# A change to a kernel

A Trainium2 kernel in raw Bass. Each change is traced through the code before it is run; then its result is given, and at the end why.

## The inputs

The reference program's inputs, by name, type and shape:

~~~text
x: float32 [16, 256, 512]
ctx_1024: float32 [16, 256, 512]
g_xattn: float32 [1]
g_ffn: float32 [1]
L0_xattn_Wq: float32 [512, 512]
L0_xattn_Wkv: float32 [512, 1024]
L0_ffn_gate_w: float32 [512, 8]
L0_ffn_gate_b: float32 [8]
L0_ffn_w1: float32 [8, 512, 512]
L0_ffn_b1: float32 [8, 512]
L0_ffn_w2: float32 [8, 512, 512]
L0_ffn_b2: float32 [8, 512]
L0_ffn_w3: float32 [8, 512, 512]
L0_ffn_b3: float32 [8, 512]
~~~

## The kernel

This version passes the check below. Parts that the changes do not touch are left out, as marked.

~~~python
from contextlib import ExitStack
import numpy as np
import concourse.bass as bass
from concourse import mybir
F32 = mybir.dt.float32
F32R = mybir.dt.float32r
I32 = mybir.dt.int32
U32 = mybir.dt.uint32
BF16 = mybir.dt.bfloat16
ALU = mybir.AluOpType
ACT = mybir.ActivationFunctionType
AX_X = mybir.AxisListType.X
P = 128
B, S, D, E = 16, 256, 512, 8
TOK = B * S
TOPK = 2
DC = D // P
RC = S // P
TILE = 352
# ... lines 20 to 24 left out
NT = (TOK * TOPK + E * (TILE - 1)) // TILE
REGION = TILES_MAX * TILE
NSLOT = E * REGION
GLO = 32
EPS = 1e-5
SCALE = 1.0 / float(np.sqrt(D))
def need(eng, sem, value):
    if not isinstance(value, int) or value > 0:
        eng.wait_ge(sem, value)
# ... lines 34 to 47 left out
QB = 32
# ... lines 49 to 52 left out
KNOWN = B - 4
EARLY = 8
# ... lines 55 to 67 left out
    for left in range(AHEAD, 0, -1):
# ... lines 69 to 71 left out
def flamingo_block(nc, x, x_t, ctx_t, g_xattn, g_ffn, wq_t, wk_t, wv, gate_w, gate_b,
# ... lines 73 to 77 left out
    rows_dram = nc.dram_tensor("rows_dram", (TILE, D), F32).ap()
# ... lines 79 to 81 left out
    with ExitStack() as ctx:
        def sem(name):
            return ctx.enter_context(nc.semaphore(name))
        def alloc(stack, name, shape, dt):
            return stack.enter_context(nc.sbuf_tensor(name, shape, dt))
# ... lines 87 to 92 left out
        tg_ffn = alloc(ctx, "tg_ffn", [P, 1], F32)
# ... lines 94 to 108 left out
        tile_onehot = alloc(ctx, "tile_onehot", [P, E, NT], F32)
        part = alloc(ctx, "part", [P, DC], F32)
        v_add = alloc(ctx, "v_add", [P, E, DC], F32)
        v_sum = alloc(ctx, "v_sum", [P, E, DC], F32)
# ... lines 113 to 190 left out
        with ExitStack() as ph:
# ... lines 192 to 198 left out
            wb = alloc(ph, "wb", [P, TILE, 2], F32)
# ... lines 200 to 207 left out
            bias = [alloc(ph, f"bias{n}", [P, DC], F32) for n in range(3)]
            idx = alloc(ph, "idx", [P, TH, 2], U32)
            nb3 = alloc(ph, "nb3", [P, DC], F32)
            wsum = alloc(ph, "wsum", [P, 1], F32)
            acc = alloc(ph, "acc", [P, DC], F32)
            h_hi1 = alloc(ph, "h_hi1", [P, DC, TILE], F32R)
            h_lo1 = alloc(ph, "h_lo1", [P, DC, TILE], F32R)
            bias_last = alloc(ph, "bias_last", [P, DC], F32)
            nb3_last = alloc(ph, "nb3_last", [P, DC], F32)
            wsum_last = alloc(ph, "wsum_last", [P, 1], F32)
            acc_last = alloc(ph, "acc_last", [P, DC], F32)
            part_last = alloc(ph, "part_last", [P, DC], F32)
# ... lines 220 to 222 left out
            h_hi, h_lo = [h_hi0, h_hi1], [h_lo0, h_lo1]
            w_hi, w_lo = [w_hi0, w_hi1, w_hi2], [w_lo0, w_lo1, w_lo2]
        with ExitStack() as ph:
            vs_rest = alloc(ph, "vs_rest", [P, DC, E], F32)
            v3 = alloc(ph, "v3", [P, DC, 3, E], BF16)
            v_rows = alloc(ph, "v_rows", [P, 2, D], F32)
            v24 = alloc(ph, "v24", [3 * E, D], BF16)
        bank = [ctx.enter_context(nc.psum_tensor(f"bank{n}", [P, 512], F32)) for n in range(8)]
# ... lines 231 to 236 left out
        def layer_banks(n, m):
            first = {(0, 0): (0, 1, 2, 6), (0, 1): (4, 5, 6, 0), (1, 0): (0, 1, 2, 3),
                     (2, 0): (4, 5, 6, 0), (1, 1): (1, 2, 3, 7)}
            own = (0, 1, 2, 3) if n == 1 else (4, 5, 6, 7)
            return [bank[b] for b in (first.get((n, m), own) if isinstance(m, int) else own)]
        def row_banks(m):
            first = {0: (1, 2, 0), 1: (4, 5, 3), 2: (1, 2, 3)}
            return [bank[b] for b in (first.get(m, (0, 1, 2)) if isinstance(m, int) else (0, 1, 2))]
        first_qa = [bank[0], bank[1], bank[2], bank[7]]
        def gate_banks(m):
            return [bank[4], bank[5]] if isinstance(m, int) and m == B - 1 else bG
# ... lines 248 to 250 left out
        R_PROB = bR[:, 256:256 + RC * E]
# ... lines 252 to 284 left out
        v_acc = sem("v_acc")
# ... lines 286 to 289 left out
        w_los = [sem(f"w_los{n}") for n in range(3)]
# ... lines 291 to 294 left out
        l_done = [sem(f"l_done{n}") for n in range(3)]
        relu_done = [sem(f"relu_done{n}") for n in range(2)]
        h_his = [sem(f"h_his{n}") for n in range(2)]
        h_los = [sem(f"h_los{n}") for n in range(2)]
        bn_step, gate_step = sem("bn_step"), sem("gate_step")
        gate_low_done = sem("gate_low_done")
# ... lines 301 to 306 stand in the diff
        NTOP, NSTEP = 6, 9
        NEARLY, NTAB = 11, 17
        waited = {name: sem(f"waited_{name}") for name in ("sp", "act", "pool", "dve", "pe")}
        def buf(m, parity):
            return m - KNOWN + 1 if isinstance(m, int) and m > KNOWN else parity
        def sends_by_end(n):
# ... lines 313 to 326 stand in the diff
            return n - pool_rows(n)
        def wait_alone(eng, name):
            eng.sem_inc(waited[name], 1)
        def tiles_in_use(eng):
            eng.wait_ge(table_step, NTAB)
# ... lines 332 to 338 left out
        def _(sp):
# ... lines 340 to 345 left out
            sp.dma_start(g_raw[:, 0:1], g_xattn.rearrange("(a n) -> a n", a=1).broadcast_to([P, 1])).then_inc(s_small, 16)
            sp.dma_start(g_raw[:, 1:2], g_ffn.rearrange("(a n) -> a n", a=1).broadcast_to([P, 1])).then_inc(s_small, 16)
# ... lines 348 to 355 left out
            def store_xn2(m):
                need(sp, xn2_ready, RC * (m + 1))
                sp.dma_start(xn2_v[bass.ds(m, 1)].rearrange("a p c d -> p a c d"),
                             xn2[:].rearrange("p (a c) d -> p a c d", a=1)).then_inc(xn2_out, 16)
            def load_gate_rows(m):
                need(sp, xn2_out, 16 * (m + 1))
                need(sp, gt_ready, m)
                for q in range(NQ):
                    rows = xn2_dram[bass.ds(m * S, S), q * P:(q + 1) * P].rearrange("(g b) d -> b g d", b=QB)
                    sp.dma_start(gate_rows[q * QB:(q + 1) * QB], rows).then_inc(gate_rows_in, 16)
            def batch(b, parity):
                if exists(b + 1, B) and not (isinstance(b, int) and b + 1 == 0):
                    need(sp, c_los, b + 1)
                    sp.dma_start(c_raw[:], ctx_t[b + 1] if isinstance(b, int) else
                                 ctx_t[bass.ds(b + 1, 1)].rearrange("a p c s -> (a p) c s")).then_inc(c_in, 16)
                if exists(b + 3, B):
# ... lines 372 to 375 left out
                    sp.dma_start(x_all[:, bass.ds(b + 3, 1)], x_v[bass.ds(b + 3, 1)].rearrange("a p c d -> p a c d")
# ... lines 377 to 379 left out
                if exists(b + 2, B) and not (isinstance(b, int) and b + 2 == 0):
                    need(sp, xt_los, b + 2)
                    sp.dma_start(xt_raw[:], x_t[b + 2] if isinstance(b, int) else
                                 x_t[bass.ds(b + 2, 1)].rearrange("a p c s -> (a p) c s")).then_inc(xt_in, 16)
# ... lines 384 to 387 left out
            def load_w(n, m):
# ... lines 389 to 391 left out
                def load():
# ... lines 393 to 395 left out
                    else:
                        for q in range(NQ):
                            rows = w_dram[0][bass.ds(e, 1), :, q].rearrange("a (i k) d -> i (a k) d", k=DC)
                            sp.dma_start(w_raw[0][q * QB:(q + 1) * QB], rows).then_inc(w_in[0], 16)
# ... lines 400 to 470 left out
            def load_quarters(m):
# ... lines 472 to 475 left out
                for q in range(NQ):
                    rows = rows_dram[:, q * P:(q + 1) * P].rearrange("(g b) d -> b g d", b=QB)
# ... lines 478 to 501 left out
            tiles = tiles_in_use(sp)
# ... lines 503 to 512 left out
        def _(pool):
# ... lines 514 to 529 left out
            def inverse_deviation(mv, rn, done, m):
                wait_alone(pool, "pool")
                pool.tensor_scalar(rn[:, 0, :], mv[:, :, 1], EPS, None, ALU.add).then_inc(done, 1)
                pool.wait_ge(done, 4 * m + 1)
                pool.tensor_tensor(rn[:, 1, :], rn[:, 0, :], mhalf[:], ALU.pow).then_inc(done, 1)
                pool.wait_ge(done, 4 * m + 2)
                wait_alone(pool, "pool")
            def norm1_scale(m):
# ... lines 538 to 540 left out
                pool.tensor_scalar(rn1[:, 2, :], rn1[:, 1, :], SCALE, None, ALU.mult).then_inc(ln1_small, 1)
                pool.tensor_scalar(rn1[:, 3, :], rn1[:, 1, :], -SCALE, None, ALU.mult).then_inc(ln1_small, 1)
            def norm2_scale(m):
# ... lines 544 to 546 left out
                pool.tensor_scalar(rn2[:, 2, :], mv2[:, :, 0], -1.0, None, ALU.mult).then_inc(ln2_small, 1)
                pool.wait_ge(ln2_small, 4 * m + 3)
                pool.tensor_tensor(rn2[:, 3, :], rn2[:, 2, :], rn2[:, 1, :], ALU.mult).then_inc(ln2_small, 1)
            def context_low(m):
                need(pool, c_his, m + 1)
                pool.tensor_tensor(c_lo[:], c_raw[:], c_hi[:].bitcast(F32), ALU.subtract).then_inc(c_los, 1)
# ... lines 553 to 574 left out
            def gather(m):
# ... lines 576 to 583 left out
                rows = xn2_dram[0:KNOWN * S] if isinstance(m, int) and m < EARLY else xn2_dram
                for c, (_, n) in enumerate(CHUNKS):
                    pool.indirect_dma_start(xg[0:n, c], None, rows,
                                            bass.IndirectOffsetOnAxis(ap=idx[0:n, c, 0:1], axis=0)
                                            ).then_inc(gathered, 16)
            def h_low(n, m):
# ... lines 590 to 592 left out
                for k in range(2):
                    pool.wait_ge(h_his[n], 2 * m + k + 1)
                    pool.tensor_tensor(h_lo[n][:, 2 * k:2 * k + 2], h[:, 2 * k:2 * k + 2],
                                       h_hi[n][:, 2 * k:2 * k + 2].bitcast(F32), ALU.subtract).then_inc(h_los[n], 1)
            for n in range(DC):
                pool.wait_ge(s_wk_hi, n + 1)
                pool.tensor_tensor(wk_lo[:, n], wk_raw[:, n], wk_hi[:, n].bitcast(F32), ALU.subtract
# ... lines 600 to 610 left out
            h_low(1, 1)
            h_low(0, 2)
            gather(4)
            def tile(j, left):
                if has_tile(3, left):
                    gather(j + 3)
# ... lines 617 to 627 stand in the diff
                need(act, nbias_ready, 2 * (m + 1))
                need(act, tp_done, m)
                for c in range(RC):
                    act.activation(pexp[:, c], bS[:, c * S:(c + 1) * S], ACT.Exp, bias=nbias[:, c:c + 1],
                                   scale=rn1[:, 2, c:c + 1], accum_out=ssum[:, c:c + 1]).then_inc(exp_done, 1)
            def xt_high(m):
                act.wait_ge(xt_in, 16 * (m + 1))
                need(act, qa_done, 2 * m)
                act.activation(by_row(xt_hi), by_token(xt_raw), ACT.Copy).then_inc(xt_his, 1)
            def v_high(m):
                need(act, pv_done, 2 * m)
                for k in range(RC):
                    need(act, v_done, 2 * m + k + 1)
                    act.activation(v_hi[:, k], bV[k][:], ACT.Copy).then_inc(v_his, 1)
            def context_high(m):
                need(act, c_in, 16 * (m + 1))
                need(act, v_done, 2 * m)
                act.activation(c_hi[:], c_raw[:], ACT.Copy).then_inc(c_his, 1)
            def pt_high(m):
                need(act, tp_done, m + 1)
                act.activation(pt_hi[:], bS[:].rearrange("p (c s) -> p c s", c=RC), ACT.Copy).then_inc(pt_his, 1)
            def gt_high_late(m):
                need(act, gate_done, m)
                act.wait_ge(gt_ready, m + 1)
                act.activation(gt_hi[:], gt_raw[:], ACT.Copy).then_inc(gt_his, 2)
            def gt_high(m):
                need(act, gate_done, m)
                for k in range(2):
                    need(act, tg_done, 2 * (m - GATE_BLOCKS) + k + 1)
                    act.activation(gt_hi[:, 2 * k:2 * k + 2], gate_banks(m)[k][:].rearrange("p (c s) -> p c s", c=2),
                                   ACT.Copy).then_inc(gt_his, 1)
            def qa_high(m):
                need(act, sc_done, m)
                if isinstance(m, int) and m == 0:
                    for n in range(DC):
                        act.wait_ge(qa_done, n // 2 + 1)
                        copied = act.activation(qa_hi[:, n], first_qa[n][:, 0:S], ACT.Copy)
# ... lines 665 to 667 left out
                for k in range(2):
                    need(act, qa_done, 2 * m + k + 1)
                    act.activation(qa_hi[:, 2 * k:2 * k + 2], bQ[k][:].rearrange("p (c s) -> p c s", c=2),
                                   ACT.Copy).then_inc(qa_his, 1)
            def gate_low(m):
                act.wait_ge(gate_done, m + 1)
                act.activation(logit_low[:], R_LOGIT_LOW, ACT.Identity, bias=gb[:, 0:1]).then_inc(gate_low_done, 1)
            def gate_exp(m):
                need(act, gmax_ready, m + 1)
                act.activation(R_LOGIT, logit[:], ACT.Exp, bias=gmax[:, 0:1], accum_out=gsum[:, 0:1]
# ... lines 678 to 735 left out
            def split_last_w(m):
                act.wait_ge(w_in[2], W_IN[2] * (m + 1))
                act.wait_ge(l_done[0], 2 * (m + 1))
                act.activation(w_hi[0][:], w_raw[2][:], ACT.Copy).then_inc(w_his[2], 1)
            def last_relu(m):
                act.wait_ge(b_in[1], 16 * (m + 1))
                act.wait_ge(l_done[0], 2 * (m + 1))
                for k in range(2):
                    act.wait_ge(l_done[1], 2 * m + k + 1)
                    act.wait_ge(h_los[0], 2 * m + k + 1)
                    for oc in range(2 * k, 2 * k + 2):
                        act.activation(h[:, oc], layer_banks(1, m)[oc][:, 0:TILE], ACT.Relu,
                                       bias=bias[1][:, oc:oc + 1]).then_inc(relu_done[1], 1)
                    act.wait_ge(relu_done[1], DC * m + 2 * k + 2)
                    act.activation(et_hi[:, 2 * k:2 * k + 2], h[:, 2 * k:2 * k + 2], ACT.Copy).then_inc(h_his[1], 1)
            def split_w(n, m):
                act.wait_ge(w_in[n], W_IN[n] * (m + 1))
                need(act, l_done[n], 2 * m)
                act.activation(w_hi[n][:], w_raw[n][:], ACT.Copy).then_inc(w_his[n], 1)
# ... lines 755 to 758 left out
            def relu_half(n, m, k):
                act.wait_ge(l_done[n], 2 * m + k + 1)
# ... lines 761 to 764 left out
                for oc in range(2 * k, 2 * k + 2):
                    act.activation(h[:, oc], layer_banks(n, m)[oc][:, 0:TILE], ACT.Relu,
                                   bias=bias[n][:, oc:oc + 1]).then_inc(relu_done[n], 1)
# ... lines 768 to 770 left out
                act.wait_ge(relu_done[n], DC * m + 2 * k + 2)
                act.activation(h_hi[n][:, 2 * k:2 * k + 2], h[:, 2 * k:2 * k + 2], ACT.Copy).then_inc(h_his[n], 1)
# ... lines 773 to 776 left out
            def et_high(m, chunks=range(TH)):
                need(act, l_done[0], 2 * m)
                if not isinstance(m, int):
                    act.wait_ge(et_ready, m - BY_BLOCKS + 1)
                    act.activation(et_hi[:], et[:], ACT.Copy).then_inc(et_his, TH)
                    return
                for c in chunks:
                    a, n = CHUNKS[c]
                    act.wait_ge(te_done, TH * m + c + 1)
                    act.activation(et_hi[:, :, a:a + n], row_banks(m)[c][:, 0:DC * n].rearrange("p (c s) -> p c s", c=DC),
                                   ACT.Copy).then_inc(et_his, 1)
# ... lines 788 to 814 left out
            def tile(j, left):
                if left == 1:
                    split_last_w(j)
                    last_relu(j)
                elif has_tile(0, left):
                    split_w(2, j)
                    relu(1, j)
                if has_tile(1, left):
                    split_w(1, j + 1)
                    relu(0, j + 1)
                if has_tile(2, left):
                    split_w(0, j + 2)
                    et_high(j + 2)
            tile(1, AHEAD + 1)
            tile_pipeline(act, tile, tiles_in_use(act))
            def v_half(k):
# ... lines 831 to 843 stand in the diff
        def _(dve):
            dve.wait_ge(s_iota, 6)
            dve.wait_ge(s_pool_const, 5)
            dve.tensor_copy(ident_half[:], ident[:]).then_inc(s_half, 1)
            dve.tensor_copy(tri_half[:], tri[:]).then_inc(s_half, 1)
            dve.tensor_copy(iota_e[:], iota_i[:]).then_inc(s_conv, 1)
            dve.tensor_copy(ebase[:], ebase_i[:]).then_inc(s_conv, 1)
            dve.tensor_copy(jidx[:], jidx_i[:]).then_inc(s_conv, 1)
            dve.tensor_copy(base[:, 0], ebase_i[:]).then_inc(s_conv, 1)
            dve.tensor_scalar(thr[:], jidx_i[:, 0:TILES_MAX], float(TILE), None, ALU.mult).then_inc(s_conv, 1)
            dve.memset(gw[:].bitcast(F32), 0.0).then_inc(s_gw_zero, 1)
            dve.memset(v_sum[:], 0.0).then_inc(v_step, 1)
            dve.wait_ge(v_step, 1)
            dve.wait_ge(s_conv, 5)
            for n, less in enumerate((TILE, 1)):
                dve.scalar_tensor_tensor(out=thr_e[:, n], in0=thr[:].unsqueeze(1).broadcast_to([P, E, TILES_MAX]),
                                         scalar=float(less), in1=ebase[:].unsqueeze(2).broadcast_to([P, E, TILES_MAX]),
                                         op0=ALU.add, op1=ALU.add).then_inc(s_conv, 1)
            dve.tensor_scalar(first_row[:], jidx[:], float(TILE), None, ALU.mult).then_inc(s_conv, 1)
            dve.wait_ge(s_conv, 8)
            def stats(src_batch, st, mv, done, step_sem_base):
                wait_alone(dve, "dve")
                for c in range(RC):
                    dve.bn_stats(st[:, c], x_all[:, bass.ds(src_batch, 1), c].rearrange("p a d -> p (a d)")
# ... lines 868 to 870 left out
                for c in range(RC):
                    dve.bn_aggr(mv[:, c], st[:, c]).then_inc(done, 1)
            def low(dst, src, hi, done):
                dve.tensor_tensor(dst, src, hi.bitcast(F32), ALU.subtract).then_inc(done, 1)
            def two(bk):
                return bk[:].rearrange("p (c s) -> p c s", c=2)
            def exp_bias(m):
# ... lines 878 to 882 left out
                dve.tensor_tensor(nbias[:], smax[:], rn1[:, 3, :], ALU.mult).then_inc(nbias_ready, 1)
# ... lines 884 to 902 left out
            def gt_low_late(m):
                dve.wait_ge(gt_his, 2 * (m + 1))
                dve.tensor_tensor(gt_lo[:], gt_raw[:], gt_hi[:].bitcast(F32), ALU.subtract).then_inc(gt_los, 2)
# ... lines 906 to 909 left out
            def slots(m, parity):
                k = buf(m, parity)
                dve.wait_ge(rank_done, m + 1)
                dve.tensor_copy(ind24[:, bass.ds(m * S, S)], R_IND).then_inc(slot_step, 1)
                dve.tensor_tensor(base[:, 1], base[:, 0], R_TOT[:, 0:E], ALU.add).then_inc(slot_step, 1)
                dve.wait_ge(slot_step, NSTEP * m + 2)
                dve.tensor_tensor(full[:].rearrange("p c e -> p (c e)"), R_RANK,
                                  base[:].rearrange("p c e -> p (c e)"), ALU.add).then_inc(slot_step, 1)
                dve.wait_ge(slot_step, NSTEP * m + 3)
                dve.tensor_tensor(base[:, 0], base[:, 1], R_TOT[:, E:2 * E], ALU.add).then_inc(slot_step, 1)
# ... lines 920 to 922 left out
                dve.tensor_reduce(pos[:], prod[:], AX_X, ALU.add).then_inc(slot_step, 1)
# ... lines 924 to 1046 left out
            def write_table(do, first, n):
                rows = slice(first, first + n)
# ... lines 1049 to 1079 left out
            def wq_minus_mean(n):
                dve.wait_ge(s_wq_in[n], 16)
                dve.tensor_reduce(wq_mean[:, n, 0:1], wq_raw[:, n], AX_X, ALU.add).then_inc(s_wq_sum, 1)
                dve.wait_ge(s_wq_sum, n + 1)
                dve.tensor_scalar(wq_mean[:, n, 1:2], wq_mean[:, n, 0:1], -1.0 / D, None, ALU.mult).then_inc(s_wq_mean, 1)
# ... lines 1085 to 1100 left out
            def w_low(n, m):
                dve.wait_ge(w_his[n], m + 1)
                low(w_lo[n][:], w_raw[n][:], w_hi[n][:], w_los[n])
            def first_w_low(n, k):
                dve.wait_ge(w_first_hi if (n, k) == (0, 0) else w_his[n], 1)
                low(w_lo[n][:, 2 * k:2 * k + 2], w_raw[n][:, 2 * k:2 * k + 2], w_hi[n][:, 2 * k:2 * k + 2],
                    w_first_lo if k == 0 else w_los[n])
            def last_w_low(m):
                dve.wait_ge(w_his[2], m + 1)
                dve.wait_ge(l_done[0], 2 * (m + 1))
                low(w_lo[0][:], w_raw[2][:], w_hi[0][:], w_los[2])
            def last_h_rest(m):
                for k in range(2):
                    dve.wait_ge(h_his[1], 2 * m + k + 1)
                    low(et_lo[:, 2 * k:2 * k + 2], h[:, 2 * k:2 * k + 2], et_hi[:, 2 * k:2 * k + 2], h_los[1])
# ... lines 1116 to 1120 left out
            def et_low(m, chunks=range(TH)):
                if not isinstance(m, int):
                    dve.wait_ge(et_his, TH * (m + 1))
                    dve.tensor_tensor(et_lo[:], et[:], et_hi[:].bitcast(F32), ALU.subtract).then_inc(et_los, TH)
# ... lines 1125 to 1130 left out
            def h_rest(n, m, halves=range(2)):
                for k in halves:
                    dve.wait_ge(h_his[n], 2 * m + k + 1)
                    low(h_lo[n][:, 2 * k:2 * k + 2], h[:, 2 * k:2 * k + 2], h_hi[n][:, 2 * k:2 * k + 2], h_los[n])
            def weights_of(m):
                dve.wait_ge(b_in[2], 16 * (m + 1))
                dve.wait_ge(wb_in, 16 * (m + 1))
                dve.tensor_scalar(nb3[:], bias[2][:], -1.0, None, ALU.mult).then_inc(wsum_step, 1)
                dve.tensor_reduce(wsum[:], wb[:, :, 1], AX_X, ALU.add).then_inc(wsum_step, 1)
            def weights_of_last(m):
                dve.wait_ge(last_bias_in, 16)
                dve.wait_ge(last_wb_in, 16)
                dve.tensor_scalar(nb3_last[:], bias_last[:], -1.0, None, ALU.mult).then_inc(wsum_step, 1)
                dve.tensor_reduce(wsum_last[:], wb_last[:, :, 1], AX_X, ALU.add).then_inc(wsum_step, 1)
                dve.wait_ge(wsum_step, 2 * m + 2)
            def weighted(z, oc, nb, w, total):
                dve.scalar_tensor_tensor(out=z, in0=z, scalar=nb[:, oc:oc + 1], in1=w[:, :, 1], op0=ALU.max, op1=ALU.mult,
                                         accum_out=total[:, oc:oc + 1]).then_inc(tail_small, 1)
            def add_to_v(m, out, b, ws, total, cols, begun):
                need(dve, v_acc, 2 * begun)
                dve.scalar_tensor_tensor(out=out[:, cols], in0=b[:, cols], scalar=ws[:, 0:1], in1=total[:, cols],
                                         op0=ALU.mult, op1=ALU.add).then_inc(part_done, 1)
                dve.wait_ge(part_done, begun + 1)
                n = cols.stop - cols.start
                dve.tensor_tensor(v_add[:, :, cols], out[:, cols].unsqueeze(1).broadcast_to([P, E, n]),
                                  tile_onehot[:, :, bass.ds(m, 1)].broadcast_to([P, E, n]), ALU.mult
# ... lines 1157 to 1171 stand in the diff
            slots(B - 3, (B - 3) % 2)
            v_low(B - 1)
            pt_low(B - 1)
            gt_low(B - 2)
            et_low(0, range(2))
            first_w_low(0, 0)
# ... lines 1178 to 1198 left out
            weighted_sum(0)
            w_low(2, 1)
            full_table()
            w_low(1, 2)
            et_low(3)
            w_low(0, 3)
            weights_of(1)
# ... lines 1206 to 1214 stand in the diff
                    h_rest(1, j)
                if has_tile(1, left):
                    w_low(1, j + 1)
                    h_rest(0, j + 1)
                if has_tile(2, left):
                    if not isinstance(j, int):
                        transpose_blocks(j + 2)
                weights_of(j)
# ... lines 1223 to 1279 stand in the diff
            def split_product(out_ap, left, right, done=None):
                n = len(left[0])
                for i in range(n):
                    lh, ll, rh, rl = left[0][i], left[1][i], right[0][i], right[1][i]
                    pe.matmul(out_ap, lh, rh, start=(i == 0), stop=False)
                    pe.matmul(out_ap, lh, rl, start=False, stop=False)
                    last = pe.matmul(out_ap, ll, rh, start=False, stop=(i == n - 1))
                if done is not None:
                    last.then_inc(done, 1)
            def cols(hi, lo, a, width):
                return ([hi[:, c, a:a + width] for c in range(hi.shape[1])],
                        [lo[:, c, a:a + width] for c in range(lo.shape[1])])
            def transpose_rows(src, banks, done):
                for dc in range(DC):
                    for c in range(RC):
                        last = pe.transpose(banks[dc // 2][:, (dc % 2) * S + c * P:(dc % 2) * S + (c + 1) * P],
                                            src[:, c, dc::DC], ident[:])
                    if dc % 2 == 1:
                        last.then_inc(done, 1)
# ... lines 1299 to 1302 left out
            for c in range(DC):
# ... lines 1304 to 1309 left out
                for n in range(DC):
                    rows = slice(n * P, (n + 1) * P)
                    pe.matmul(bA[n][:], wq_hi[:, c, rows], wk_lo[:, c], start=False, stop=False)
                    last = pe.matmul(bA[n][:], wq_lo[:, c, rows], wk_hi[:, c], start=False, stop=(c == DC - 1))
                    if c == DC - 1:
                        last.then_inc(a_mm, 1)
            pe.wait_ge(s_pool_const, 5)
            pe.wait_ge(s_half, 2)
            def scores(m):
# ... lines 1319 to 1321 left out
                for c in range(RC):
                    split_product(bS[:, c * S:(c + 1) * S], cols(qa_hi, qa_lo, c * P, P), cols(c_hi, c_lo, 0, S),
                                  sc_done if c == RC - 1 else None)
            def values(m, c):
# ... lines 1326 to 1329 left out
                split_product(bV[c][:], cols(c_hi, c_lo, c * P, P), cols(wv_hi, wv_lo, 0, D), v_done)
            def values_with_ranks(m, c, ranked):
                need(pe, x2_done, 2 * m)
                for i in range(DC):
# ... lines 1334 to 1338 left out
                    last = pe.matmul(bV[c][:], cl, wv_hi[:, i], start=False, stop=(i == DC - 1))
                last.then_inc(v_done, 1)
            def ranks(m):
# ... lines 1342 to 1345 left out
                for c in range(RC):
                    last = pe.matmul(bR[0:3 * E, c * P:(c + 1) * P], ind3[:, c].rearrange("p r e -> p (r e)"),
                                     ident_half[:], start=True, stop=True)
                last.then_inc(rank_done, 1)
            def pt_transposes(m):
                need(pe, exp_done, RC * (m + 1))
                for k in range(RC):
                    for c in range(RC):
                        last = pe.transpose(bS[:, k * S + c * P:k * S + (c + 1) * P],
                                            pexp[:, c, k * P:(k + 1) * P], ident[:])
                last.then_inc(tp_done, 1)
# ... lines 1357 to 1362 left out
            def x_times_a(m, between=None):
                need(pe, xt_los, m + 1)
                if isinstance(m, int) and m == 0:
                    for c in range(DC):
                        pe.wait_ge(a_los, c + 1)
                        for n in range(DC):
                            rows = slice(n * P, (n + 1) * P)
# ... lines 1370 to 1372 left out
                            last = pe.matmul(out, a_lo[:, c, rows], xt_hi[:, c], start=False, stop=(c == DC - 1))
# ... lines 1374 to 1382 left out
            def gate_logits(m):
# ... lines 1384 to 1390 left out
                for i in range(1, DC):
                    last = pe.matmul(bR[0:GLO + E, 0:S], gw[:, i], gt_hi[:, i], start=False, stop=(i == DC - 1))
# ... lines 1393 to 1400 left out
            def gate_transposes(m):
                need(pe, probs_ready, m + 1)
                wait_alone(pe, "pe")
                for c in range(RC):
                    rows = slice(c, None, RC) if by_dve(m) else slice(c * P, (c + 1) * P)
                    last = pe.transpose(R_PROB[:, c * E:(c + 1) * E], probs[:, rows], ident[0:E, 0:E])
# ... lines 1407 to 1447 left out
            def layer1_first():
                need(pe, et_los, TH)
                for k in range(2):
                    pe.wait_ge(w_first_lo if k == 0 else w_los[0], 1)
                    for oc in range(2):
                        z = layer_banks(0, 0)[oc][:, 0:TILE]
                        rows = slice(oc * P, (oc + 1) * P)
                        for i in range(2 * k, 2 * k + 2):
                            pe.matmul(z, w_hi[0][:, i, rows], et_hi[:, i], start=(i == 0), stop=False)
                            pe.matmul(z, w_hi[0][:, i, rows], et_lo[:, i], start=False, stop=False)
                            last = pe.matmul(z, w_lo[0][:, i, rows], et_hi[:, i], start=False, stop=(i == DC - 1))
# ... lines 1459 to 1472 left out
            def layer2_first():
                for k in range(2):
                    pe.wait_ge(w_first_lo if k == 0 else w_los[1], 2 - k)
                    need(pe, h_los[0], k + 1)
                    for oc in range(2):
                        z = layer_banks(1, 0)[oc][:, 0:TILE]
                        rows = slice(oc * P, (oc + 1) * P)
                        for i in range(2 * k, 2 * k + 2):
                            pe.matmul(z, w_hi[1][:, i, rows], h_hi[0][:, i], start=(i == 0), stop=False)
                            pe.matmul(z, w_hi[1][:, i, rows], h_lo[0][:, i], start=False, stop=False)
                            last = pe.matmul(z, w_lo[1][:, i, rows], h_hi[0][:, i], start=False, stop=(i == DC - 1))
                last.then_inc(l_done[1], 1)
# ... lines 1485 to 1495 left out
            def layer3_half(m, k):
                need(pe, w_los[2], m + 1)
                need(pe, h_los[1], 2 * (m + 1))
                need(pe, relu_done[0], DC * (m + 1) + (3 if k == 0 and isinstance(m, int) and m == 0 else 2 + 2 * k))
                layer_half(2, m, k)
            def layer3_piece(out, oc, chunks, w3, src):
                rows = slice(oc * P, (oc + 1) * P)
                z = out[:, 0:TILE]
                for i in chunks:
                    pe.matmul(z, w3[0][:, i, rows], src[0][:, i], start=(i == 0), stop=False)
                    pe.matmul(z, w3[0][:, i, rows], src[1][:, i], start=False, stop=False)
                    last = pe.matmul(z, w3[1][:, i, rows], src[0][:, i], start=False, stop=(i == DC - 1))
                if chunks[-1] == DC - 1:
                    last.then_inc(last_done, 1)
            def row_transposes(m, chunks=range(TH)):
                need(pe, gathered, 16 * TH * (m + 1))
                for c in chunks:
# ... lines 1513 to 1518 left out
                    elif isinstance(m, int) and m == 2:
                        need(pe, relu_done[1], 2 + c)
                    else:
                        need(pe, relu_done[1], DC * (m - 2) + c + 1)
                    for dc in range(DC):
                        last = pe.transpose(row_banks(m)[c][:, dc * n:(dc + 1) * n], xg[0:n, c, dc::DC],
                                            ident[0:n, 0:n])
                    last.then_inc(te_done, 1)
# ... lines 1527 to 1544 left out
            gate_logits(B - 1)
            layer1_half(1, 0)
            layer1_half(1, 1)
            gate_transposes(B - 1)
            row_transposes(2)
            layer3_half(0, 0)
# ... lines 1551 to 1556 stand in the diff
                if has_tile(1, left):
                    layer1_half(j + 1, 0)
# ... lines 1559 to 1567 stand in the diff
            tiles = tiles_in_use(pe)
            tile_pipeline(pe, tile, tiles)
            last = tiles - 1
# ... lines 1571 to 1579 stand in the diff
                for n in numbers:
                    pe.wait_ge(v24_ready, n // B + 1)
                    if n >= 4 and by_pool(n - 4):
                        pe.wait_ge(res_copied, pool_rows(n - 3))
                    elif n >= 4:
                        pe.wait_ge(res_dve, dve_rows(n - 3))
                    k = n // B
                    for c in range(RC):
                        r = (n % B) * RC + c
# ... lines 1589 to 1613 stand in the diff
    lead = a.shape[:-2]
    a = a.reshape(*lead, a.shape[-2] // P, P, a.shape[-1])
    return np.ascontiguousarray(np.swapaxes(a, -3, -2))
def kernel(x, ctx_1024, g_xattn, g_ffn, L0_xattn_Wq, L0_xattn_Wkv, L0_ffn_gate_w, L0_ffn_gate_b,
           L0_ffn_w1, L0_ffn_b1, L0_ffn_w2, L0_ffn_b2, L0_ffn_w3, L0_ffn_b3):
    import concourse.bacc as _bacc
# ... lines 1620 to 1642 left out
    xn2_dram = nc.dram_tensor("xn2_dram", (TOK, D), F32).ap()
# ... lines 1644 to 1648 left out
~~~

## The check

Each version is built for the chip and then run in the instruction-level simulator with its race detector on. The run must end, and the outputs must be finite and agree with the reference within bounds. A version can fail by a data race, a semaphore race, a deadlock, NaN or inf, wrong values, a read of memory that it has not written, or a refusal by the build. The simulator fills memory that was never written with NaN and refuses most reads of bytes that still belong to an earlier tile. The race detector takes semaphore waits and drains, with what follows from them, as order. Queue order serves between TensorE's matmuls and transposes, except in the row-tile case below; on another engine it does not order a compute instruction's write after an earlier compute instruction's read, whatever the distance. It also counts as data races, when nothing orders them, two engines on one PSUM bank and 32-partition quadrant, reads included; two matmuls from different row tiles of one tiling mode into one bank and quadrant; and two Pool instructions in which different Q7 cores both read or both write the same 16 partitions, the cores being counted from each operand's start partition. A wait on an engine's compute instruction covers its earlier compute instructions. Most reads of SBUF or PSUM bytes last written under another tensor's name are refused, padding included.

## Change 1, to the kernel above

~~~diff
--- before.py
+++ after.py
@@ -301,6 +301,7 @@
         tail_small, wsum_step, part_done = sem("tail_small"), sem("wsum_step"), sem("part_done")
         v_step, vt_done, v24_ready = sem("v_step"), sem("vt_done"), sem("v24_ready")
         last_done = sem("last_done")
+        v_pool = sem("v_pool")
         last_bias_in, last_wb_in = sem("last_bias_in"), sem("last_wb_in")
         o_done, out_sent = sem("o_done"), sem("out_sent")
         res_dve, res_copied, res_pool = sem("res_dve"), sem("res_copied"), sem("res_pool")
@@ -313,14 +314,15 @@
             return sum(1 for m in range(B) if buf(m, m % 2) == n)
         UNITS = 2 * B
         LAST_SUM = 12
-        unit_banks = [bank[n] for n in (4, 5, 6, 0)]
+        V_POOL = 13
+        unit_banks = [bank[n] for n in (4, 0, 5, 6)]
         def unit_rows(n):
             k = n // B
             return x_all[:, n % B, :, k * D // 2:(k + 1) * D // 2]
         def unit_sum(n):
             return unit_banks[n % 4][:].rearrange("p (c d) -> p c d", c=RC)
         def by_pool(n):
-            return n % 4 == 3
+            return n in (2, 5, 8) or (n > B and n % 3 == 2)
         def pool_rows(n):
             return sum(1 for i in range(n) if by_pool(i))
         def dve_rows(n):
@@ -617,11 +619,52 @@
             tiles = tiles_in_use(pool)
             pool.wait_ge(xn2_out, 16 * B)
             tile_pipeline(pool, tile, tiles)
-            for n in filter(by_pool, range(UNITS)):
-                pool.wait_ge(res_copied, pool_rows(n + 1))
-                rows = unit_rows(n)
-                pool.tensor_tensor(rows, v_rows[:, (n // 4) % 2].rearrange("p (c d) -> p c d", c=RC), rows, ALU.add
-                                   ).then_inc(res_pool, 1)
+            def add_units(units):
+                for n in filter(by_pool, units):
+                    pool.wait_ge(res_copied, pool_rows(n + 1))
+                    rows = unit_rows(n)
+                    pool.tensor_tensor(rows, v_rows[:, pool_rows(n) % 2].rearrange("p (c d) -> p c d", c=RC), rows, ALU.add
+                                       ).then_inc(res_pool, 1)
+            half = slice(2, DC)
+            v_half = v_sum[:, :, half]
+            v_turn = v_half.rearrange("p e c -> p c e")
+            def by_expert(t):
+                return t[:, half].unsqueeze(1).broadcast_to([P, E, 2])
+            def of_tile(m):
+                return tile_onehot[:, :, bass.ds(m, 1)].broadcast_to([P, E, 2])
+            def second_half():
+                pool.wait_ge(v_acc, 2 * tiles)
+                wait_alone(pool, "pool")
+                pool.tensor_scalar(part[:, half], bias[2][:, half], wsum[:, 0:1], None, ALU.mult).then_inc(v_pool, 1)
+                pool.tensor_scalar(part_last[:, half], bias_last[:, half], wsum_last[:, 0:1], None, ALU.mult
+                                   ).then_inc(v_pool, 1)
+                pool.wait_ge(v_pool, 2)
+                pool.wait_ge(tail_small, DC * (tiles - 2) + 6)
+                pool.tensor_tensor(part[:, half], part[:, half], acc[:, half], ALU.add).then_inc(v_pool, 1)
+                pool.wait_ge(v_pool, 3)
+                pool.tensor_tensor(v_add[:, :, half], by_expert(part), of_tile(tiles - 2), ALU.mult).then_inc(v_pool, 1)
+                pool.wait_ge(v_pool, 4)
+                pool.tensor_tensor(v_half, v_half, v_add[:, :, half], ALU.add).then_inc(v_pool, 1)
+                pool.wait_ge(tail_small, DC * tiles)
+                pool.tensor_tensor(part_last[:, half], part_last[:, half], acc_last[:, half], ALU.add).then_inc(v_pool, 1)
+                pool.wait_ge(v_pool, 6)
+                pool.tensor_tensor(v_add[:, :, half], by_expert(part_last), of_tile(tiles - 1), ALU.mult
+                                   ).then_inc(v_pool, 1)
+                pool.wait_ge(v_pool, 7)
+                pool.tensor_tensor(v_half, v_half, v_add[:, :, half], ALU.add).then_inc(v_pool, 1)
+                pool.wait_ge(v_pool, 8)
+                pool.tensor_scalar(vs_rest[:, half], v_turn, tg_ffn[:, 0:1], None, ALU.mult).then_inc(v_pool, 1)
+                pool.wait_ge(v_pool, 9)
+                pool.tensor_copy(v3[:, half, 0], vs_rest[:, half]).then_inc(v_pool, 1)
+                pool.wait_ge(v_pool, 10)
+                pool.tensor_tensor(vs_rest[:, half], vs_rest[:, half], v3[:, half, 0], ALU.subtract).then_inc(v_pool, 1)
+                pool.wait_ge(v_pool, 11)
+                pool.tensor_copy(v3[:, half, 1], vs_rest[:, half]).then_inc(v_pool, 1)
+                pool.wait_ge(v_pool, 12)
+                pool.tensor_tensor(v3[:, half, 2], vs_rest[:, half], v3[:, half, 1], ALU.subtract).then_inc(v_pool, 1)
+            add_units(range(B))
+            second_half()
+            add_units(range(B, UNITS))
         @block.scalar
         def _(act):
             def exp(m):
@@ -831,13 +874,13 @@
                 act.wait_ge(vt_done, k + 1)
                 if k == 1:
                     act.wait_ge(o_done, B)
-                act.activation(v24[:, k * D // 2:(k + 1) * D // 2], bank[k][0:3 * E, 0:D // 2], ACT.Copy
+                act.activation(v24[:, k * D // 2:(k + 1) * D // 2], bank[1][0:3 * E, k * D // 2:(k + 1) * D // 2], ACT.Copy
                                ).then_inc(v24_ready, 1)
             v_half(0)
             for n in filter(by_pool, range(UNITS)):
                 act.wait_ge(o_done, n + 1)
                 need(act, res_pool, pool_rows(n) - 1)
-                act.activation(v_rows[:, (n // 4) % 2], unit_banks[n % 4][:], ACT.Copy).then_inc(res_copied, 1)
+                act.activation(v_rows[:, pool_rows(n) % 2], unit_banks[n % 4][:], ACT.Copy).then_inc(res_copied, 1)
                 if n == B - 1:
                     v_half(1)
         @block.vector
@@ -1157,15 +1200,13 @@
                                   ).then_inc(v_acc, 1)
                 dve.wait_ge(v_acc, 2 * begun + 1)
                 dve.tensor_tensor(v_sum[:, :, cols], v_sum[:, :, cols], v_add[:, :, cols], ALU.add).then_inc(v_acc, 1)
-            def weighted_cols(m, cols):
+            def weighted_sum(m):
                 dve.wait_ge(wsum_step, 2 * m + 2)
-                for oc in range(cols.start, cols.stop):
+                for oc in range(DC):
                     if oc % 2 == 0:
                         dve.wait_ge(l_done[2], 2 * m + oc // 2 + 1)
                     weighted(layer_banks(2, m)[oc][:, 0:TILE], oc, nb3, wb, acc)
                     dve.wait_ge(tail_small, DC * m + oc + 1)
-            def weighted_sum(m):
-                weighted_cols(m, slice(0, DC))
                 add_to_v(m, part, bias[2], wsum, acc, slice(0, DC), m)
             exp_bias(B - 1)
             two_best(B - 3)
@@ -1206,9 +1247,6 @@
             weighted_sum(1)
             def tile(j, left):
                 if left == 1:
-                    last_w_low(j)
-                    last_h_rest(j)
-                    weights_of_last(j)
                     return
                 if has_tile(0, left):
                     w_low(2, j)
@@ -1223,57 +1261,59 @@
                 if has_tile(2, left):
                     w_low(0, j + 2)
                     et_low(j + 2)
-                if left == 2:
-                    weighted_cols(j, slice(0, 2))
-                    add_to_v(j, part, bias[2], wsum, acc, slice(0, 2), j)
-                else:
+                if left > 2:
                     weighted_sum(j)
             tiles = tiles_in_use(dve)
             tile_pipeline(dve, tile, tiles)
             last, before_last = tiles - 1, tiles - 2
-            first, second = slice(0, 2), slice(2, DC)
-            z_second = [bank[6], bank[7]]
-            z_last = [bank[4], bank[5], bank[2], bank[3]]
-            def rest_of_sum(oc, done):
+            first = slice(0, 2)
+            z_before = [bank[4], bank[5], bank[6], bank[7]]
+            z_last = [bank[4], bank[0], bank[2], bank[3]]
+            dve.wait_ge(wsum_step, 2 * before_last + 2)
+            def sum_before(oc, done):
                 dve.wait_ge(last_done, done)
-                weighted(z_second[oc - 2][:, 0:TILE], oc, nb3, wb, acc)
+                weighted(z_before[oc][:, 0:TILE], oc, nb3, wb, acc)
             def last_sum(oc, done):
                 dve.wait_ge(last_done, done)
                 weighted(z_last[oc][:, 0:TILE], oc, nb3_last, wb_last, acc_last)
-            def v_parts(k):
-                c = first if k == 0 else second
-                half = v_sum[:, :, c].rearrange("p e c -> p c e")
-                dve.tensor_scalar(v3[:, c, 0], half, tg_ffn[:, 0:1], None, ALU.mult).then_inc(v_step, 1)
-                dve.wait_ge(v_step, 4 * k + 2)
-                dve.scalar_tensor_tensor(out=vs_rest[:, c], in0=half, scalar=tg_ffn[:, 0:1], in1=v3[:, c, 0],
+            def v_parts():
+                half = v_sum[:, :, first].rearrange("p e c -> p c e")
+                dve.tensor_scalar(v3[:, first, 0], half, tg_ffn[:, 0:1], None, ALU.mult).then_inc(v_step, 1)
+                dve.wait_ge(v_step, 2)
+                dve.scalar_tensor_tensor(out=vs_rest[:, first], in0=half, scalar=tg_ffn[:, 0:1], in1=v3[:, first, 0],
                                          op0=ALU.mult, op1=ALU.subtract).then_inc(v_step, 1)
-                dve.wait_ge(v_step, 4 * k + 3)
-                dve.tensor_copy(v3[:, c, 1], vs_rest[:, c]).then_inc(v_step, 1)
-                dve.wait_ge(v_step, 4 * k + 4)
-                dve.tensor_tensor(v3[:, c, 2], vs_rest[:, c], v3[:, c, 1], ALU.subtract).then_inc(v_step, 1)
+                dve.wait_ge(v_step, 3)
+                dve.tensor_copy(v3[:, first, 1], vs_rest[:, first]).then_inc(v_step, 1)
+                dve.wait_ge(v_step, 4)
+                dve.tensor_tensor(v3[:, first, 2], vs_rest[:, first], v3[:, first, 1], ALU.subtract).then_inc(v_step, 1)
             def add_units(units):
                 for n in units:
                     if not by_pool(n):
                         dve.wait_ge(o_done, n + 1)
                         rows = unit_rows(n)
                         dve.tensor_tensor(rows, unit_sum(n), rows, ALU.add).then_inc(res_dve, 1)
-            sums = DC * before_last + 2
-            rest_of_sum(2, 1)
-            last_sum(0, 2)
-            last_sum(1, 3)
-            dve.wait_ge(tail_small, sums + 3)
-            add_to_v(last, part_last, bias_last, wsum_last, acc_last, first, tiles - 1)
+            sums = DC * before_last
+            dve.wait_ge(tail_small, sums)
+            sum_before(0, 1)
+            last_w_low(last)
+            last_h_rest(last)
+            weights_of_last(last)
+            sum_before(1, 2)
+            dve.wait_ge(tail_small, sums + 2)
+            add_to_v(before_last, part, bias[2], wsum, acc, first, before_last)
+            last_sum(0, 3)
+            last_sum(1, 4)
+            dve.wait_ge(tail_small, sums + 4)
+            add_to_v(last, part_last, bias_last, wsum_last, acc_last, first, last)
             dve.wait_ge(v_acc, 2 * tiles)
-            v_parts(0)
-            rest_of_sum(3, 4)
-            last_sum(2, 5)
-            add_units(range(0, LAST_SUM))
-            last_sum(3, 6)
-            dve.wait_ge(tail_small, sums + 6)
-            add_to_v(before_last, part, bias[2], wsum, acc, second, tiles)
-            add_to_v(last, part_last, bias_last, wsum_last, acc_last, second, tiles + 1)
-            dve.wait_ge(v_acc, 2 * tiles + 4)
-            v_parts(1)
+            v_parts()
+            sum_before(2, 5)
+            add_units(range(0, 4))
+            sum_before(3, 6)
+            add_units(range(4, 8))
+            last_sum(2, 7)
+            add_units(range(8, LAST_SUM))
+            last_sum(3, 8)
             add_units(range(LAST_SUM, UNITS))
         @block.tensor
         def _(pe):
@@ -1551,6 +1591,8 @@
             ranks(B - 1)
             layer3_half(0, 1)
             def tile(j, left):
+                if left == 1:
+                    return
                 if has_tile(0, left):
                     layer2_half(j, 0, left)
                     layer2_half(j, 1, left)
@@ -1559,9 +1601,8 @@
                     layer1_half(j + 1, 1)
                 if has_tile(2, left) and isinstance(j, int):
                     row_transposes(j + 2)
-                if left > 1:
+                if left > 2:
                     layer3_half(j, 0)
-                if left > 2:
                     layer3_half(j, 1)
             tile(1, AHEAD + 1)
             pe.wait_ge(et_los, TH * BY_BLOCKS)
@@ -1571,9 +1612,12 @@
             before_w, before_h = (w_hi[2], w_lo[2]), (h_hi[1], h_lo[1])
             last_w, last_h = (w_hi[0], w_lo[0]), (et_hi, et_lo)
             def v_turned(k):
-                pe.wait_ge(v_step, 4 * k + 5)
+                if k == 0:
+                    pe.wait_ge(v_step, 5)
+                else:
+                    pe.wait_ge(v_pool, V_POOL)
                 for c in range(2):
-                    turned = pe.matmul(bank[k][0:3 * E, c * P:(c + 1) * P],
+                    turned = pe.matmul(bank[1][0:3 * E, (2 * k + c) * P:(2 * k + c + 1) * P],
                                        v3[:, 2 * k + c].rearrange("p r e -> p (r e)"), ident_half[:], start=True, stop=True)
                 turned.then_inc(vt_done, 1)
             def units(numbers):
@@ -1589,25 +1633,49 @@
                         added = pe.matmul(unit_banks[n % 4][:, c * D // 2:(c + 1) * D // 2], ind24[:, r * P:(r + 1) * P],
                                           v24[:, k * D // 2:(k + 1) * D // 2], start=True, stop=True)
                     added.then_inc(o_done, 1)
+            pe.wait_ge(w_los[2], tiles - 1)
+            pe.wait_ge(h_los[1], 2 * (tiles - 1))
+            pe.wait_ge(relu_done[0], DC * last + 2)
+            layer3_piece(bank[4], 0, range(DC), before_w, before_h)
+            pe.wait_ge(w_los[1], tiles)
+            pe.wait_ge(relu_done[1], DC * last)
+            for k in range(2):
+                pe.wait_ge(h_los[0], 2 * last + k + 1)
+                for oc in range(DC):
+                    z = layer_banks(1, last)[oc][:, 0:TILE]
+                    rows = slice(oc * P, (oc + 1) * P)
+                    for i in range(2 * k, 2 * k + 2):
+                        pe.matmul(z, w_hi[1][:, i, rows], h_hi[0][:, i], start=(i == 0), stop=False)
+                        pe.matmul(z, w_hi[1][:, i, rows], h_lo[0][:, i], start=False, stop=False)
+                        end = pe.matmul(z, w_lo[1][:, i, rows], h_hi[0][:, i], start=False, stop=(i == DC - 1))
+                    if k == 1 and oc % 2 == 1:
+                        end.then_inc(l_done[1], 1)
+            pe.wait_ge(relu_done[0], DC * tiles)
+            layer3_piece(bank[5], 1, range(DC), before_w, before_h)
+            pe.wait_ge(w_los[2], tiles)
+            pe.wait_ge(tail_small, DC * (tiles - 2) + 1)
+            for k in range(2):
+                pe.wait_ge(h_los[1], 2 * last + k + 1)
+                for oc in range(2):
+                    layer3_piece(bank[4 - 4 * oc], oc, range(2 * k, 2 * k + 2), last_w, last_h)
             layer3_piece(bank[6], 2, range(DC), before_w, before_h)
-            pe.wait_ge(w_los[2], tiles)
-            pe.wait_ge(tail_small, DC * (tiles - 2) + 2)
-            for k in range(2):
-                need(pe, h_los[1], 2 * last + k + 1)
-                for oc in range(2):
-                    layer3_piece(bank[4 + oc], oc, range(2 * k, 2 * k + 2), last_w, last_h)
-            layer3_piece(bank[7], 3, range(DC), before_w, before_h)
-            layer3_piece(bank[2], 2, range(3), last_w, last_h)
+            layer3_piece(bank[7], 3, range(2), before_w, before_h)
             v_turned(0)
-            layer3_piece(bank[2], 2, range(3, DC), last_w, last_h)
-            layer3_piece(bank[3], 3, range(0, 1), last_w, last_h)
-            units(range(0, 2))
-            layer3_piece(bank[3], 3, range(1, 2), last_w, last_h)
+            layer3_piece(bank[7], 3, range(2, 3), before_w, before_h)
+            units(range(0, 1))
+            layer3_piece(bank[7], 3, range(3, DC), before_w, before_h)
+            units(range(1, 2))
+            layer3_piece(bank[2], 2, range(1), last_w, last_h)
             units(range(2, 3))
-            layer3_piece(bank[3], 3, range(2, 3), last_w, last_h)
+            layer3_piece(bank[2], 2, range(1, 2), last_w, last_h)
+            pe.wait_ge(tail_small, DC * (tiles - 2) + 5)
             units(range(3, 4))
-            layer3_piece(bank[3], 3, range(3, DC), last_w, last_h)
-            units(range(4, B))
+            layer3_piece(bank[2], 2, range(2, DC), last_w, last_h)
+            units(range(4, 6))
+            layer3_piece(bank[3], 3, range(2), last_w, last_h)
+            units(range(6, 8))
+            layer3_piece(bank[3], 3, range(2, DC), last_w, last_h)
+            units(range(8, B))
             v_turned(1)
             units(range(B, UNITS))
 def _chunks(a):
~~~

### Trace

1. The hunks in order:
 - New semaphore `v_pool`.
 - `V_POOL = 13`; `unit_banks` goes from (4,5,6,0) to (4,0,5,6); `by_pool` goes from `n % 4 == 3` to {2,5,8} plus `n > B and n % 3 == 2`.
 - Pool: `add_units`, with `v_rows` slot `pool_rows(n) % 2`, and `second_half`, which finishes columns 2:4 of `v_sum` and `v3`.
 - ACT: `v_half` reads `bank[1]` for both halves and uses the new `v_rows` slot. Its loop is otherwise unchanged.
 - DVE: `weighted_sum` is merged; the `left == 1` tile is empty; the tail is reordered with `sum_before`, `last_sum` and one `v_parts`.
 - PE: tile `left == 1` is skipped; no `layer3_half` at `left == 2`; `v_turned` uses `bank[1]` and `v_pool`; the last layer 2 and the layer 3 pieces are written out and interleaved with units.

2. `by_pool` values with B = 16 and UNITS = 32. The first clause gives 2, 5, 8. The second gives 17, 20, 23, 26, 29. `pool_rows` at these is 0 to 7, so the `v_rows` slots alternate 0,1,0,1. ACT waits `res_pool >= pool_rows(n) - 1`: for n = 8 that is 1, meaning unit 2 has left slot 0. Pool's wait is `res_copied >= pool_rows(n + 1)`, 3 for n = 8. Slot reuse is ordered.

3. Unit bank reuse on PE. For n = 6, `by_pool(2)` holds and the wait is `res_copied >= pool_rows(3) = 1`. For n = 4 it is `res_dve >= dve_rows(1) = 1`. For n = 9 it is `res_copied >= 2`, for n = 12 it is 3. Each matches the reader of unit n - 4 in the same bank.

4. Does unit 0 in bank 4 overwrite something DVE still reads? `units(range(0, 1))` follows `v_turned(0)`, which waits `v_step >= 5`. DVE reaches that after `sum_before(0)`, `sum_before(1)`, `last_sum(0)` and `last_sum(1)`, so banks 4, 5 and 0 are free for units 0, 2 and 1. Unit 3 takes bank 6, last read by `sum_before(2)`. PE waits `tail_small >= DC*(tiles-2)+5`, and the increments are before-0, before-1, last-0, last-1, before-2, so the fifth is the right one.

5. Layer 3 pieces. `last_done` order on PE is: before-0, before-1, last-0, last-1, before-2, before-3, last-2, last-3. DVE waits 1, 2, 3, 4, 5, 6, 7, 8 for exactly these. The last tile's oc 0 rewrites bank 4 after `tail_small >= DC*(tiles-2)+1`, which is `sum_before(0)`. Its oc 1 goes to bank 0, read by `last_relu` at k = 0; PE waits `h_los[1] >= 2*last+1`, which follows `h_his[1]`, issued behind those relus. Bank 1 for `v_turned` is covered by the same chain. Banks 2 and 3 follow `h_los[1] >= 2*last+2`.

6. Is there a cycle between DVE and PE at the head of the tail? DVE first waits `last_done >= 1`. PE's first piece needs `w_los[2] >= tiles-1`, `h_los[1] >= 2*(tiles-1)` and `relu_done[0]`. The two `_los` counts come from DVE's `w_low(2, j)` and `h_rest(1, j)` in the `left == 2` tile, before the tail. `last_h_rest` waits on ACT's `last_relu`, which needs `l_done[1]`. PE increments that at oc = 1 and oc = 3 of its written-out layer 2, without needing `sum_before(1)`. No cycle arises here.

7. Pool's `second_half`. It runs after units 2, 5, 8 and waits `v_acc >= 2*tiles`. DVE produces two per add. Full sums for tiles 0 to tiles-3 give 2*(tiles-2), and two first-half adds bring the count to 2*tiles. The `add_to_v` calls pass `begun` = before_last and last, in line. DVE's later work does not touch columns 2:4 of `part`, `v_add` or `v_sum`. `wsum_last` and `nb3_last` come before that count. `acc[:, 2:4]` needs sums +5 and +6: the wait is `DC*(tiles-2)+6`. `acc_last[:, 2:4]` is covered by `DC*tiles`, which is sums + 8. The `v_pool` increments are 2, then 3, 4, 5, 6, 7, 8, 9, 10, 11, 12, 13, so 13 matches `V_POOL`. All operands are SBUF, as Pool requires, and dependent instructions have semaphore waits between them.

8. The second transposed half. PE runs `units(range(8, B))`, then `v_turned(1)`, which waits `v_pool >= 13` and raises `vt_done` to 2. Next `units(range(B, UNITS))` starts with n = 16: `pe.wait_ge(v24_ready, n // B + 1)` asks for 2. Who supplies the second increment? `v24_ready` is raised in ACT's `v_half(k)`, once per call. `v_half(0)` is called before the loop. The second call is the unchanged line `if n == B - 1: v_half(1)`, inside `for n in filter(by_pool, range(UNITS))`.

9. Running that loop: n takes 2, 5, 8, 17, 20, 23, 26, 29. B - 1 = 15. Under the old rule 15 % 4 = 3 put 15 in the filter. Under the new rule 15 is not in (2, 5, 8), and `n > B` fails, so 15 is filtered out. The body never sees n == 15 and `v_half(1)` is never emitted. The hunk shows ACT's code through to `@block.vector`, so no call follows the loop.

10. The state that results. After unit 8, ACT goes to n = 17 and waits `o_done >= 18`. PE has issued units 0 to 15, so `o_done` stops at 16, and PE waits `v24_ready >= 2` while it stands at 1. DVE finishes its units below 16 and waits `o_done >= 17`. Pool finishes `second_half` and waits `res_copied >= 4`, which stands at 3. No queue holds an instruction that can advance any of them. This does not depend on timing or on the value of `tiles`.

11. Could another fault be met sooner? The bank and count checks of steps 3 to 7 closed. `vs_rest`, `v3` and `v_rows` share space with an earlier phase whose layout is partly left out, but DVE and ACT already wrote these tensors in the tail, and Pool's writes follow `v_acc >= 2*tiles`. No certain race is seen there. The missing `v_half(1)` is met on every schedule, so the forecast is a run that stops at unit 16 with PE, ACT, DVE and Pool all waiting.

Verdict before the run: it deadlocks (chance of passing: 3 in 100).

### Result

The version deadlocked.

~~~text
DeadlockException: Deadlock detected!
simulate(): machine quiescent with 21 timeline(s) still parked — deadlock:
  core 0 I-1841: parked on SemWait { wait: SyncWait { sync_type: semaphore, id: 227, ant_name: Some("res_dve"), wait_mode: sem_ge_imm, wait_value: Some(14), wait_reg: None }, receive_overhead_ns: 0 }
  core 0 I-2449: parked on SemWait { wait: SyncWait { sync_type: semaphore, id: 228, ant_name: Some("res_copied"), wait_mode: sem_ge_imm, wait_value: Some(4), wait_reg: None }, receive_overhead_ns: 35 }
  core 0 I-3286: parked on SemWait { wait: SyncWait { sync_type: semaphore, id: 225, ant_name: Some("o_done"), wait_mode: sem_ge_imm, wait_value: Some(18), wait_reg: None }, receive_overhead_ns: 4 }
  core 0 I-4715: parked on SemWait { wait: SyncWait { sync_type: semaphore, id: 225, ant_name: Some("o_done"), wait_mode: sem_ge_imm, wait_value: Some(17), wait_reg: None }, receive_overhead_ns: 7 }
[cut]
~~~

## Trying a fix

Step 9 found it: `v_half(1)` is never emitted. The message fits step 10: `o_done` 18 is ACT's wait, 17 DVE's, `res_copied` 4 Pool's; `res_dve` 14 is likely a store's. The rest is cut. The call must follow the last Pool unit below B.

~~~diff
--- before.py
+++ after.py
@@ -882,5 +882,5 @@
                 need(act, res_pool, pool_rows(n) - 1)
                 act.activation(v_rows[:, pool_rows(n) % 2], unit_banks[n % 4][:], ACT.Copy).then_inc(res_copied, 1)
-                if n == B - 1:
+                if pool_rows(n + 1) == pool_rows(B):
                     v_half(1)
         @block.vector
~~~

`pool_rows(n + 1) == pool_rows(B)` holds only at n = 8, where both are 3, so `v_half(1)` is emitted once, before unit 17. Its waits on `vt_done` 2 and `o_done` 16 need no later ACT work, since units up to 15 ask for at most three copies. `v24_ready` then reaches 2. The remaining risk is a race in the second half of the units, or in left-out store lines, that the deadlock hid. Chance of passing: 85 in 100.

The patched version passed the check.

The pass confirms that the guard now emits `v_half(1)` and that the bank and `v_pool` order holds in the simulator; the patched version was not run on a chip. This cures the fault and gives up no part of the change. The call still sits in the filtered loop, so a `by_pool` with no unit below B would lose it again. Giving the `res_dve` 14 wait to a store was a guess at left-out lines.

## Why change 1 failed

The rule comes from the code: a wait can end only if the program contains the increments that it counts. An increment issued inside a filtered loop exists only if the filter lets its trip through. Before the change `n % 4 == 3` accepted 15, which kept the call in the passing kernel.

A chip would hang too; the Trainium skill on debugging hangs lists an unsatisfiable set of semaphore waits as a usual cause.

The trace in hindsight. The forecast was right, and by the real cause. Step 9 decided it, by listing the filtered values and finding 15 absent; step 10 gave the counts at which the queues stop. Step 11 rested on a partly left-out layout when it dismissed a space fault around `vs_rest`, `v3` and `v_rows`; the pass of the patched version bears it out in the simulator. Step 6 is wrong that DVE first waits for `last_done`: its waits on `wsum_step` and `tail_small` come before, and DVE's own earlier instructions raise both counts, so no cycle follows. The trace named no second fault, and none showed: the patched version alters only the guard of the call and keeps the bank and `v_pool` ordering of steps 3 to 7.

To carry over. When a predicate that selects loop trips is changed, list its new values and compare them with every test on the trip number inside a loop filtered by it. A call guarded by a trip that is now filtered out takes its semaphore increments with it.
